# A change to a kernel

A Trainium2 kernel in Tile for eight cores. Each change is traced through the code before it is run; then its result is given, and at the end why.

## The inputs

From the reference program:

~~~python
kernel_name = 'mk_early_fusion_d1_tok_img512_r4_610bca'
~~~

The reference program's inputs, by name, type and shape, before any split over the cores:

~~~text
x: bfloat16 [64, 3, 96, 96]
txt: bfloat16 [64, 77, 128]
L0_tok_W_main: bfloat16 [64, 768]
L0_tok_b_main: bfloat16 [64]
L0_tok_W_sx: bfloat16 [16, 768]
L0_tok_b_sx: bfloat16 [16]
L0_tok_W_sy: bfloat16 [16, 768]
L0_tok_b_sy: bfloat16 [16]
L0_tok_ln_g: bfloat16 [128]
L0_tok_ln_b: bfloat16 [128]
L0_attn_Wq: bfloat16 [128, 512]
L0_attn_Wkv: bfloat16 [128, 1024]
L0_attn_Wo: bfloat16 [512, 128]
L0_attn_bo: bfloat16 [128]
L0_ffn_gate_w: bfloat16 [16, 128]
L0_ffn_expert_bias: bfloat16 [16]
L0_ffn_shared_gate_up: bfloat16 [256, 128]
L0_ffn_shared_down: bfloat16 [128, 128]
L0_ffn_expert_gate_up: bfloat16 [16, 256, 128]
L0_ffn_expert_down: bfloat16 [16, 128, 128]
~~~

## The kernel

This version passes the check below. Lines that stand in the diff are not repeated here, as marked.

~~~python
from concourse import mybir
import concourse.bass as bass
# ... lines 3 to 8 stand in the diff
S = 113
NI = 36
NT = 77
H4 = 4 * S
EPS = 1e-5
def input_shard_spec():
    return {"x": (CORES, None, None, None), "txt": (CORES, None, None)}
def kernel(tc, ins, outs):
# ... lines 17 to 59 stand in the diff
        nc.sync.dma_start_transpose(out=gwT[:], in_=ins["L0_ffn_gate_w"][:, :])
        nc.sync.dma_start_transpose(out=guT[:, :, 4096:4352], in_=ins["L0_ffn_shared_gate_up"][:, :])
# ... lines 62 to 302 stand in the diff
                inc = cc.remote_dma_broadcast_einops(every[hf][:], mine[hf][:], remote_sem=recv, repeat="R p f -> S p R f")
                cc.wait_inc(recv, inc, acquire=[every[hf][:]])
            nc.sync.dma_start(out=out.rearrange("(r g b) s d -> g r (b s) d", g=2, b=4)[hf].rearrange("r (p j) d -> p r (j d)", j=4),
                              in_=every[hf][:])
~~~

## The check

Each version is built for the chip and then run in the instruction-level simulator with its race detector on. The run must end, and the outputs must be finite and agree with the reference within bounds. A version can fail by a data race, a semaphore race, a deadlock, NaN or inf, wrong values, a read of memory that it has not written, or a refusal by the build. The simulator fills memory that was never written with NaN and refuses most reads of bytes that still belong to an earlier tile. Tile gives a tile its slot at its first write; tiles of one tag take their slots in the order in which the code first writes them, while other ready work may be reordered; a deadlock over slots is found when the kernel is built.

## Change 1, to the kernel above

~~~diff
--- before.py
+++ after.py
@@ -3,6 +3,7 @@
 ALU = mybir.AluOpType
 ACT = mybir.ActivationFunctionType
 BF = mybir.dt.bfloat16
+HF = mybir.dt.float16
 F32 = mybir.dt.float32
 AX = mybir.AxisListType
 CORES = ("core_a", "core_b", "hbm")
@@ -17,43 +18,47 @@
     nc = tc.nc
     V, A, P, T = nc.vector, nc.scalar, nc.gpsimd, nc.tensor
     out = outs[0]
-    with tc.sbuf_pool(name="cst", bufs=1) as cst, tc.sbuf_pool(name="wk", bufs=2) as wk:
-        A.preload_act_table_set("natural_log_exp_and_others")
+    with tc.sbuf_pool(name="cst", bufs=1) as cst, tc.sbuf_pool(name="wk", bufs=2) as wk, \
+            tc.psum_pool(name="ps", bufs=1) as ps:
+        mm = lambda shape, dt, name: ps.tile(shape, dt, name=name, tag="mm", bufs=2)
+        pair = lambda tag, name, rows=128: ps.tile([rows, 2, 512], F32, name=name, tag=tag)
         xs = cst.tile([96, 3, 8, 96], BF, name="xs")
-        for h in range(12):
-            eng = nc.sync if h % 2 == 0 else nc.scalar
-            eng.dma_start(out=xs[h * 8:(h + 1) * 8], in_=ins["x"][:, :, h * 8:(h + 1) * 8, :])
-        hT = cst.tile([128, 8, S], BF, name="hT")
-        txT = cst.tile([128, 1, 616], BF, name="txT")
-        txs = cst.tile([128, 1, 16], BF, name="txs")
-        txf = ins["txt"].rearrange("b s d -> (b s) d")
-        nc.sync.dma_start_transpose(out=txT[:, :, 0:608], in_=txf[0:608, :])
-        nc.sync.dma_start_transpose(out=txs[:], in_=txf[600:616, :])
+        xsrc = ins["x"].rearrange("b c (h p) w -> c h b (p w)", p=8)
+        xeng = [nc.sync, nc.scalar, nc.gpsimd]
+        txs = cst.tile([NT, 8, 128], BF, name="txs")
         wst = cst.tile([128, 48, 16], BF, name="wst")
-        P.memset(wst[:], 0.0)
+        V.memset(wst[64:96], 0.0)
+        P.dma_start(out=txs[:], in_=ins["txt"].rearrange("b s d -> s b d"))
+        for c in range(3):
+            dst = xs[:, c].rearrange("q p w -> q (p w)")
+            xeng[c].dma_start(out=dst, in_=xsrc[c])
         wsx = ins["L0_tok_W_sx"].rearrange("o (c x) -> o c x", x=16)
         wsy = ins["L0_tok_W_sy"].rearrange("o (c x) -> o c x", x=16)
-        nc.scalar.dma_start(out=wst[0:64], in_=ins["L0_tok_W_main"].rearrange("o (c x) -> o c x", x=16))
+        nc.sync.dma_start(out=wst[0:64], in_=ins["L0_tok_W_main"].rearrange("o (c x) -> o c x", x=16))
         nc.scalar.dma_start(out=wst[64:80, :, 8:16], in_=wsx[:, :, 0:8])
         nc.scalar.dma_start(out=wst[80:96, :, 0:8], in_=wsx[:, :, 8:16])
-        nc.scalar.dma_start(out=wst[96:112], in_=wsy[:, :, :])
-        nc.scalar.dma_start(out=wst[112:128], in_=wsy[:, :, :])
+        nc.sync.dma_start(out=wst[96:128], in_=wsy.unsqueeze(0).to_broadcast([2, 16, 48, 16]))
+        wq = cst.tile([128, 512], BF, name="wq")
+        wkv = cst.tile([128, 1024], BF, name="wkv")
+        wo = cst.tile([128, 4, 128], BF, name="wo")
+        nc.sync.dma_start(out=wkv[:], in_=ins["L0_attn_Wkv"][:, :])
+        nc.scalar.dma_start(out=wq[:], in_=ins["L0_attn_Wq"][:, :])
+        A.preload_act_table_set("natural_log_exp_and_others")
         vecb = cst.tile([128, 4], BF, name="vecb")
         col = lambda n: ins[n].rearrange("(o u) -> o u", u=1)
+        idf = cst.tile([128, 128], F32, name="idf")
+        P.memset(idf[:], 0.0)
+        P.affine_select(out=idf[:], in_=idf[:], compare_op=ALU.not_equal, fill=1.0, base=0,
+                        pattern=[[-1, 128]], channel_multiplier=1)
         P.dma_start(out=vecb[0:64, 0:1], in_=col("L0_tok_b_main"))
-        P.dma_start(out=vecb[64:80, 0:1], in_=col("L0_tok_b_sx"))
-        P.dma_start(out=vecb[80:96, 0:1], in_=col("L0_tok_b_sx"))
-        P.dma_start(out=vecb[96:112, 0:1], in_=col("L0_tok_b_sy"))
-        P.dma_start(out=vecb[112:128, 0:1], in_=col("L0_tok_b_sy"))
+        P.dma_start(out=vecb[64:96, 0:1], in_=col("L0_tok_b_sx").unsqueeze(0).to_broadcast([2, 16, 1]))
+        P.dma_start(out=vecb[96:128, 0:1], in_=col("L0_tok_b_sy").unsqueeze(0).to_broadcast([2, 16, 1]))
         P.dma_start(out=vecb[:, 1:2], in_=col("L0_tok_ln_g"))
         P.dma_start(out=vecb[:, 2:3], in_=col("L0_tok_ln_b"))
         P.dma_start(out=vecb[:, 3:4], in_=col("L0_attn_bo"))
-        wq = cst.tile([128, 512], BF, name="wq")
-        wkv = cst.tile([128, 1024], BF, name="wkv")
-        wo = cst.tile([128, 4, 128], BF, name="wo")
-        nc.sync.dma_start(out=wq[:], in_=ins["L0_attn_Wq"][:, :])
-        nc.sync.dma_start(out=wkv[:], in_=ins["L0_attn_Wkv"][:, :])
         nc.sync.dma_start(out=wo[:], in_=ins["L0_attn_Wo"].rearrange("(c p) d -> p c d", p=128))
+        ebias = cst.tile([S, 16], BF, name="ebias")
+        nc.sync.dma_start(out=ebias[:], in_=ins["L0_ffn_expert_bias"].rearrange("(u e) -> u e", u=1).to_broadcast([S, 16]))
         gwT = cst.tile([128, 1, 16], BF, name="gwT")
         guT = cst.tile([128, 1, 17 * 256], BF, name="guT")
         dnT = cst.tile([128, 1, 17 * 128], BF, name="dnT")
@@ -62,241 +67,340 @@
         nc.sync.dma_start_transpose(out=dnT[:, :, 2048:2176], in_=ins["L0_ffn_shared_down"][:, :])
         nc.sync.dma_start_transpose(out=guT[:, :, 0:4096], in_=ins["L0_ffn_expert_gate_up"].rearrange("e f d -> (e f) d"))
         nc.sync.dma_start_transpose(out=dnT[:, :, 0:2048], in_=ins["L0_ffn_expert_down"].rearrange("e f d -> (e f) d"))
-        ebias = cst.tile([S, 16], BF, name="ebias")
-        nc.sync.dma_start(out=ebias[:], in_=ins["L0_ffn_expert_bias"].rearrange("(u e) -> u e", u=1).to_broadcast([S, 16]))
-        idf = cst.tile([128, 128], F32, name="idf")
-        P.memset(idf[:], 0.0)
-        P.affine_select(out=idf[:], in_=idf[:], compare_op=ALU.not_equal, fill=1.0, base=0,
-                        pattern=[[-1, 128]], channel_multiplier=1)
-        idb = cst.tile([128, 128], BF, name="idb")
-        V.tensor_copy(idb[:], idf[:])
-        cm = cst.tile([128, 128], BF, name="cm")
-        V.tensor_scalar(cm[:], idf[:], -1.0 / 128, None, ALU.add)
-        om = cst.tile([128, 128], BF, name="om")
-        V.memset(om[:], 1.0 / 128)
-        ones = cst.tile([128, 128], BF, name="ones")
-        V.memset(ones[:], 1.0)
-        epsc = cst.tile([128, 1], F32, name="epsc")
-        V.memset(epsc[:], EPS)
-        vec = cst.tile([128, 4], F32, name="vec")
-        V.tensor_copy(vec[:], vecb[:])
-        vsb = cst.tile([S, 8, 8, 65], BF, name="vsb")
-        V.memset(vsb[:, :, :, 64:65], 1.0)
         selfW = cst.tile([128, 3, 2, 128], BF, name="selfW")
         nX = cst.tile([128, 3, 2, 64], BF, name="nX")
         nY = cst.tile([128, 3, 64], BF, name="nY")
         P.memset(selfW[:], 0.0)
         P.memset(nX[:], 0.0)
         P.memset(nY[:], 0.0)
-        hnT = cst.tile([128, 8, S], BF, name="hnT")
-        h2T = cst.tile([128, 8, S], BF, name="h2T")
-        xnT = cst.tile([128, 8, S], BF, name="xnT")
-        qT = cst.tile([128, 4, 8, S], BF, name="qT")
-        kT = cst.tile([128, 4, 8, S], BF, name="kT")
+        om = cst.tile([128, 128], BF, name="om")
+        V.memset(om[:], 1.0 / 128)
+        epsc = cst.tile([128, 1], F32, name="epsc")
+        V.memset(epsc[:], EPS)
+        idb = cst.tile([128, 128], BF, name="idb")
+        V.tensor_copy(idb[:], idf[:])
+        cm = cst.tile([128, 128], BF, name="cm")
+        V.tensor_scalar(cm[:], idf[:], -1.0 / 128, None, ALU.add)
+        vsb = cst.tile([S, 8, 8, 65], HF, name="vsb")
+        P.memset(vsb[:, :, :, 64:65], 1.0)
+        idh = cst.tile([128, 128], HF, name="idh")
+        P.tensor_copy(idh[:], idf[:])
+        sel = cst.tile([8, 8, S], BF, name="sel")
+        P.tensor_copy(sel[:], idf[0:8, 0:8].unsqueeze(2).to_broadcast([8, 8, S]))
+        hT = cst.tile([128, 8, S], HF, name="hT")
+        hnT = cst.tile([128, 8, S], HF, name="hnT")
+        h2T = cst.tile([128, 8, S], HF, name="h2T")
+        xnT = cst.tile([128, 8, S], HF, name="xnT")
+        qT = cst.tile([128, 4, 8, S], HF, name="qT")
+        kT = cst.tile([128, 4, 8, S], HF, name="kT")
         oT = cst.tile([128, 4, 8, S], BF, name="oT")
         XT = cst.tile([128, 3, 2, 288], BF, name="XT")
-        def ln_core(pool, src, n, dst, gcol=None, bcol=None, view=lambda t: t):
-            cen = pool.tile([128, 512], F32, name="cen", tag="mm", bufs=2)
-            T.matmul(cen[:, 0:n], cm[:], src, start=True, stop=True)
+        def ln_rs(cen, n, mk, bias=0.0):
             sq = wk.tile([128, 512], BF, name="sq", tag="sq")
-            A.activation(sq[:, 0:n], cen[:, 0:n], ACT.Square)
-            var = pool.tile([128, 512], F32, name="var", tag="mm", bufs=2)
+            A.activation(sq[:, 0:n], cen, ACT.Square, bias=bias)
+            var = mk("var")
             T.matmul(var[:, 0:n], om[:], sq[:, 0:n], start=True, stop=True)
             rs = wk.tile([128, 512], F32, name="rs", tag="rs")
             A.activation(rs[:, 0:n], var[:, 0:n], ACT.Ln, bias=epsc[:])
             A.activation(rs[:, 0:n], rs[:, 0:n], ACT.Exp, scale=-0.5)
-            if gcol is None:
-                V.tensor_tensor(dst, view(cen[:, 0:n]), view(rs[:, 0:n]), ALU.mult)
-            else:
-                t = wk.tile([128, 512], BF, name="lnt", tag="lnt")
-                V.scalar_tensor_tensor(t[:, 0:n], cen[:, 0:n], gcol, rs[:, 0:n], ALU.mult, ALU.mult)
-                V.tensor_scalar(dst, t[:, 0:n], bcol, None, ALU.add)
-        with tc.psum_pool(name="ps", bufs=1) as ps:
-            P.tensor_copy(txT[:, 0, 608:616], txs[:, 0, 8:16])
-            txv = txT[:, 0, :].rearrange("p (b s) -> p b s", b=8)
-            P.tensor_copy(hT[:, :, NI:S], txv)
-            for hf in range(2):
-                ln_core(ps, txT[:, 0, hf * 308:(hf + 1) * 308], 308, hnT[:, hf * 4:(hf + 1) * 4, NI:S],
-                        view=lambda t: t.rearrange("p (b s) -> p b s", b=4))
-            wt = ps.tile([128, 3, 2, 128], BF, name="wt", tag="mm", bufs=2)
-            for k in range(6):
-                T.transpose(wt[:, k // 2, k % 2, :], wst[:, k * 8:(k + 1) * 8, :].rearrange("p a b -> p (a b)"), idb[:])
-            V.tensor_copy(selfW[:, :, :, 0:96], wt[:, :, :, 0:96])
-            V.tensor_copy(selfW[:, :, 1, 96:112], wt[:, :, 0, 96:112])
-            V.tensor_copy(selfW[:, :, 0, 112:128], wt[:, :, 1, 112:128])
-            V.tensor_copy(nX[:, :, :, 0:16], wt[:, :, :, 80:96])
-            V.tensor_copy(nX[:, :, :, 48:64], wt[:, :, :, 64:80])
-            V.tensor_copy(nY[:, :, 0:16], wt[:, :, 1, 96:112])
-            V.tensor_copy(nY[:, :, 48:64], wt[:, :, 0, 112:128])
-            for c in range(3):
-                xp = ps.tile([128, 6, 12, 8], BF, name="xp", tag="sc", bufs=3)
-                xr = wk.tile([96, 6, 8, 16], BF, name="xr", tag="xr", bufs=3)
-                V.tensor_copy(xr[:].rearrange("p w y x -> p y w x"), xs[:, c].rearrange("p y (w x) -> p y w x", x=16))
-                for w in range(6):
-                    T.transpose(xp[:, w].rearrange("p a b -> p (a b)"), xr[:, w].rearrange("p y x -> p (y x)"), idb[0:96, 0:96])
-                dst = XT[:, c].rearrange("p s (w h b) -> p w h s b", w=6, h=6)
-                src = xp[:].rearrange("p w (h s) b -> p w h s b", s=2)
-                for s in range(2):
-                    o = dst[:, :, :, s, :]
-                    i = src[:, :, :, s, :]
-                    if s == 0:
-                        V.tensor_copy(o, i)
-                    else:
-                        A.activation(o, i, ACT.Copy)
-            tok = ps.tile([128, 512], F32, name="tok", tag="mm", bufs=2)
-            k = 0
-            for c in range(3):
-                for s in range(2):
-                    T.matmul(tok[:, 0:288], selfW[:, c, s, :], XT[:, c, s, :], start=(k == 0), stop=False, skip_group_check=True)
-                    k += 1
-            tv = tok[:, 0:288].rearrange("p (w h b) -> p w h b", w=6, h=6)
-            for c in range(3):
-                for s in range(2):
-                    T.matmul(tok[64:96, 0:240], nX[:, c, s, 0:32], XT[:, c, s, 48:288], start=False, stop=False, skip_group_check=True)
-                    T.matmul(tok[64:96, 48:288], nX[:, c, s, 32:64], XT[:, c, s, 0:240], start=False, stop=False, skip_group_check=True)
-                xv = XT[:, c].rearrange("p s (w h b) -> p s w h b", w=6, h=6)
-                T.matmul(tv[96:128, :, 0:5, :], nY[:, c, 0:32], xv[:, 0, :, 1:6, :], start=False, stop=False, skip_group_check=True)
-                T.matmul(tv[96:128, :, 1:6, :], nY[:, c, 32:64], xv[:, 1, :, 0:5, :], start=False, stop=(c == 2), skip_group_check=True)
-            tokb = wk.tile([128, 288], BF, name="tokb", bufs=1)
-            A.activation(tokb[:], tok[:, 0:288], ACT.Identity, bias=vec[:, 0:1])
-            hI = wk.tile([128, 288], BF, name="hI", bufs=1)
-            ln_core(ps, tokb[:], 288, hI[:], gcol=vec[:, 1:2], bcol=vec[:, 2:3])
-            perm = lambda t: t.rearrange("p (w h b) -> p b h w", w=6, h=6)
-            for b2 in range(8):
-                pass
-            P.tensor_copy(hT[:, :, 0:NI].rearrange("p b (h w) -> p w h b", h=6), hI[:].rearrange("p (w h b) -> p w h b", w=6, h=6))
-            cen = ps.tile([128, 512], F32, name="cen", tag="mm", bufs=2)
-            T.matmul(cen[:, 0:288], cm[:], hI[:], start=True, stop=True)
-            sq = wk.tile([128, 512], BF, name="sq", tag="sq")
-            A.activation(sq[:, 0:288], cen[:, 0:288], ACT.Square)
-            var = ps.tile([128, 512], F32, name="var", tag="mm", bufs=2)
-            T.matmul(var[:, 0:288], om[:], sq[:, 0:288], start=True, stop=True)
-            rs = wk.tile([128, 512], F32, name="rs", tag="rs")
-            A.activation(rs[:, 0:288], var[:, 0:288], ACT.Ln, bias=epsc[:])
-            A.activation(rs[:, 0:288], rs[:, 0:288], ACT.Exp, scale=-0.5)
+            return rs
+        mk_mm = lambda name: mm([128, 512], F32, name)
+        tp = mm([128, 8, 78], BF, "tp")
+        for b in range(8):
+            T.transpose(tp[:, b, 0:NT], txs[:, b, :], idb[0:NT, 0:NT])
+        V.tensor_copy(hT[:, :, NI:S], tp[:, :, 0:NT])
+        wt = mm([128, 3, 2, 128], BF, "wt")
+        for k in range(6):
+            T.transpose(wt[:, k // 2, k % 2, :], wst[:, k * 8:(k + 1) * 8, :].rearrange("p a b -> p (a b)"), idb[:])
+        A.activation(selfW[:, :, :, 0:96], wt[:, :, :, 0:96], ACT.Copy)
+        V.tensor_copy(selfW[:, :, 1, 96:112], wt[:, :, 0, 96:112])
+        V.tensor_copy(selfW[:, :, 0, 112:128], wt[:, :, 1, 112:128])
+        V.tensor_copy(nX[:, :, :, 0:16], wt[:, :, :, 80:96])
+        V.tensor_copy(nX[:, :, :, 48:64], wt[:, :, :, 64:80])
+        V.tensor_copy(nY[:, :, 0:16], wt[:, :, 1, 96:112])
+        V.tensor_copy(nY[:, :, 48:64], wt[:, :, 0, 112:128])
+        for c in range(3):
+            xr = wk.tile([96, 6, 8, 16], BF, name="xr", tag="xr", bufs=3)
+            V.tensor_copy(xr[:].rearrange("p w y x -> p y w x"), xs[:, c].rearrange("p y (w x) -> p y w x", x=16))
+            xp = ps.tile([128, 6, 12, 8], BF, name="xp", tag=("s1", "s2", "o")[c])
             for w in range(6):
-                V.tensor_tensor(hnT[:, :, 0:NI].rearrange("p b (h w) -> p w h b", h=6)[:, w],
-                                cen[:, w * 48:(w + 1) * 48].rearrange("p (h b) -> p h b", h=6),
-                                rs[:, w * 48:(w + 1) * 48].rearrange("p (h b) -> p h b", h=6), ALU.mult)
-            gdr = [nc.dram_tensor("gdr%d" % i, [16, H4], BF) for i in range(2)]
-            Gb = [cst.tile([128, 16, H4], BF, name="Gb%d" % i) for i in range(2)]
-            for hf in range(2):
-                bs = slice(hf * 4, hf * 4 + 4)
-                hn = hnT[:, bs, :].rearrange("p b s -> p (b s)")
-                for c in range(4):
-                    qp = ps.tile([128, 512], F32, name="qp", tag="mm", bufs=2)
-                    T.matmul(qp[:, 0:H4], wq[:, c * 128:(c + 1) * 128], hn, start=True, stop=True)
-                    A.activation(qT[:, c, bs, :].rearrange("p b s -> p (b s)"), qp[:, 0:H4], ACT.Copy, scale=0.125)
-                    kp = ps.tile([128, 512], F32, name="kp", tag="mm", bufs=2)
-                    T.matmul(kp[:, 0:H4], wkv[:, c * 128:(c + 1) * 128], hn, start=True, stop=True)
-                    V.tensor_copy(kT[:, c, bs, :].rearrange("p b s -> p (b s)"), kp[:, 0:H4])
-                for b in range(hf * 4, hf * 4 + 4):
-                    vp = ps.tile([S, 512], F32, name="vp", tag="mm", bufs=2)
-                    T.matmul(vp[:], hnT[:, b, :], wkv[:, 512:1024], start=True, stop=True)
-                    A.activation(vsb[:, b, :, 0:64], vp[:].rearrange("p (h d) -> p h d", h=8), ACT.Copy)
-                for b in range(hf * 4, hf * 4 + 4):
-                    s1 = ps.tile([S, 2, 512], F32, name="s1", tag="sc", bufs=3)
-                    for c in range(4):
-                        for p in range(2):
-                            r = slice(p * 64, p * 64 + 64)
-                            T.matmul(s1[:, p, c * S:(c + 1) * S], qT[r, c, b, :], kT[r, c, b, :], start=True, stop=True)
-                    nm = wk.tile([S, 2, 4], BF, name="nm", tag="nm")
-                    V.tensor_reduce(nm[:], s1[:, :, 0:H4].rearrange("p a (c k) -> p a c k", c=4), AX.X, ALU.max, negate=True)
-                    dg = wk.tile([S, 2, 4, S], BF, name="dg", tag="dg")
-                    P.tensor_tensor(dg[:].rearrange("p a c q -> p (a c) q"),
-                                    idb[0:S, 0:S].unsqueeze(1).to_broadcast([S, 8, S]),
-                                    nm[:].rearrange("p a c -> p (a c)").unsqueeze(2).to_broadcast([S, 8, S]), ALU.mult)
-                    s2 = ps.tile([S, 2, 512], F32, name="s2", tag="sc", bufs=3)
-                    for c in range(4):
-                        for p in range(2):
-                            r = slice(p * 64, p * 64 + 64)
-                            T.matmul(s2[:, p, c * S:(c + 1) * S], kT[r, c, b, :], qT[r, c, b, :], start=(c == 0), stop=False, skip_group_check=True)
-                    for p in range(2):
-                        T.matmul(s2[:, p, 0:H4], ones[0:S, 0:S], dg[:, p].rearrange("p c q -> p (c q)"), start=False, stop=True, skip_group_check=True)
-                    pt = wk.tile([S, 2, H4], BF, name="pt", tag="pt")
-                    A.activation(pt[:], s2[:, :, 0:H4], ACT.Exp)
-                    o = ps.tile([S, 2, 512], F32, name="o", tag="sc", bufs=3)
-                    for c in range(4):
-                        for p in range(2):
-                            T.matmul(o[:, p, c * 65:(c + 1) * 65], pt[:, p, c * S:(c + 1) * S], vsb[:, b, 2 * c + p, :], start=True, stop=True)
-                    ov = o[:, :, 0:260].rearrange("p a (c d) -> p a c d", c=4)
-                    rc = wk.tile([S, 2, 4], F32, name="rc", tag="rc")
-                    V.reciprocal(rc[:], ov[:, :, :, 64])
-                    on = wk.tile([S, 4, 2, 64], BF, name="on", tag="on")
-                    for p in range(2):
-                        V.tensor_tensor(on[:, :, p, :], ov[:, p, :, 0:64], rc[:, p, :].unsqueeze(2).to_broadcast([S, 4, 64]), ALU.mult)
-                    ot = ps.tile([128, 4, 114], BF, name="ot", tag="mm", bufs=2)
-                    for c in range(4):
-                        T.transpose(ot[:, c, 0:S], on[:, c].rearrange("p a d -> p (a d)"), idb[0:S, 0:S])
-                    A.activation(oT[:, :, b, :], ot[:, :, 0:S], ACT.Copy)
-                ap_ = ps.tile([128, 512], F32, name="ap_", tag="mm", bufs=2)
-                for c in range(4):
-                    T.matmul(ap_[:, 0:H4], wo[:, c, :], oT[:, c, bs, :].rearrange("p b s -> p (b s)"), start=(c == 0), stop=(c == 3))
-                h2 = h2T[:, bs, :].rearrange("p b s -> p (b s)")
-                V.scalar_tensor_tensor(h2, ap_[:, 0:H4], vec[:, 3:4], hT[:, bs, :].rearrange("p b s -> p (b s)"), ALU.add, ALU.add)
-                ln_core(ps, h2, H4, xnT[:, bs, :].rearrange("p b s -> p (b s)"))
-                lg = ps.tile([S, 4, 16], F32, name="lg", tag="mm", bufs=2)
-                for j in range(4):
-                    T.matmul(lg[:, j, :], xnT[:, hf * 4 + j, :], gwT[:, 0, :], start=True, stop=True)
-                ex = wk.tile([S, 4, 16], F32, name="ex")
-                A.activation(ex[:], lg[:], ACT.Exp, scale=-1.0)
-                V.tensor_scalar(ex[:], ex[:], 1.0, None, ALU.add)
-                af = wk.tile([S, 4, 16], F32, name="af")
-                V.reciprocal(af[:], ex[:])
-                rsc = wk.tile([S, 4, 16], F32, name="rsc")
-                V.tensor_tensor(rsc[:], af[:], ebias[:].unsqueeze(1).to_broadcast([S, 4, 16]), ALU.add)
-                m8 = wk.tile([S, 4, 8], F32, name="m8")
-                for j in range(4):
-                    V.max(m8[:, j, :], rsc[:, j, :])
-                gt = wk.tile([S, 4, 16], F32, name="gt")
-                V.tensor_tensor(gt[:], rsc[:], m8[:, :, 2:3].to_broadcast([S, 4, 16]), ALU.is_ge)
-                V.tensor_tensor(gt[:], gt[:], af[:], ALU.mult)
-                gs = wk.tile([S, 4], F32, name="gs")
-                V.tensor_reduce(gs[:], gt[:], AX.X, ALU.add)
-                V.tensor_scalar(gs[:], gs[:], 1e-9, None, ALU.add)
-                gr = wk.tile([S, 4], F32, name="gr")
-                V.reciprocal(gr[:], gs[:])
-                gb = wk.tile([S, 4, 16], BF, name="gb")
-                V.tensor_tensor(gb[:], gt[:], gr[:].unsqueeze(2).to_broadcast([S, 4, 16]), ALU.mult)
-                gtp = ps.tile([16, 4, 114], BF, name="gtp", tag="mm", bufs=2)
-                for j in range(4):
-                    T.transpose(gtp[:, j, 0:S], gb[:, j, :], idb[0:S, 0:S])
-                gts = wk.tile([16, H4], BF, name="gts")
-                V.tensor_copy(gts[:].rearrange("p (j s) -> p j s", j=4), gtp[:, :, 0:S])
-                nc.sync.dma_start(out=gdr[hf][:, :], in_=gts[:])
-                for q4 in range(4):
-                    nc.sync.dma_start(out=Gb[hf][:, q4 * 4:q4 * 4 + 4, :],
-                                      in_=gdr[hf][q4 * 4:q4 * 4 + 4, :].unsqueeze(0).to_broadcast([128, 4, H4]))
+                T.transpose(xp[:, w].rearrange("p a b -> p (a b)"), xr[:, w].rearrange("p y x -> p (y x)"), idb[0:96, 0:96])
+            dst = XT[:, c].rearrange("p s (b h w) -> p s w h b", w=6, h=6)
+            src = xp[:].rearrange("p w (h s) b -> p s w h b", s=2)
+            V.tensor_copy(dst[:, 0], src[:, 0])
+            A.activation(dst[:, 1], src[:, 1], ACT.Copy)
+        vec = cst.tile([128, 4], F32, name="vec")
+        P.tensor_copy(vec[:], vecb[:])
+        gcm = cst.tile([128, 128], HF, name="gcm")
+        P.tensor_scalar(gcm[:], cm[:], vec[:, 1:2], None, ALU.mult)
+        tok = mm([128, 512], F32, "tok")
+        k = 0
+        for c in range(3):
+            for s in range(2):
+                T.matmul(tok[:, 0:288], selfW[:, c, s, :], XT[:, c, s, :], start=(k == 0), stop=False, skip_group_check=True)
+                k += 1
+        tx = tok[:, 0:288].rearrange("p (r w) -> p r w", w=6)
+        ty = tok[:, 0:288].rearrange("p (b r) -> p b r", b=8)
+        for c in range(3):
+            xx = XT[:, c].rearrange("p s (r w) -> p s r w", w=6)
+            xy = XT[:, c].rearrange("p s (b r) -> p s b r", b=8)
+            T.matmul(tx[64:96, :, 0:5], nX[:, c, 0, 0:32], xx[:, 0, :, 1:6], start=False, stop=False, skip_group_check=True)
+            T.matmul(ty[96:128, :, 0:30], nY[:, c, 0:32], xy[:, 0, :, 6:36], start=False, stop=False, skip_group_check=True)
+            T.matmul(tx[64:96, :, 1:6], nX[:, c, 0, 32:64], xx[:, 0, :, 0:5], start=False, stop=False, skip_group_check=True)
+            T.matmul(ty[96:128, :, 6:36], nY[:, c, 32:64], xy[:, 1, :, 0:30], start=False, stop=False, skip_group_check=True)
+            T.matmul(tx[64:96, :, 0:5], nX[:, c, 1, 0:32], xx[:, 1, :, 1:6], start=False, stop=False, skip_group_check=True)
+            T.matmul(tx[64:96, :, 1:6], nX[:, c, 1, 32:64], xx[:, 1, :, 0:5], start=False, stop=(c == 2), skip_group_check=True)
+        cb = mm([128, 4], F32, "cb")
+        T.matmul(cb[:, 0:1], cm[:], vecb[:, 2:3], start=True, stop=True)
+        cbv = cst.tile([128, 1], F32, name="cbv")
+        V.tensor_copy(cbv[:], cb[:, 0:1])
+        tokb = wk.tile([128, 288], HF, name="tokb", bufs=1)
+        A.activation(tokb[:], tok[:, 0:288], ACT.Identity, bias=vec[:, 0:1])
+        cen = mk_mm("cen")
+        T.matmul(cen[:, 0:288], cm[:], tokb[:], start=True, stop=True)
+        rs = ln_rs(cen[:, 0:288], 288, mk_mm)
+        t1 = wk.tile([128, 288], HF, name="t1", bufs=1)
+        V.tensor_tensor(t1[:], cen[:, 0:288], rs[:, 0:288], ALU.mult)
+        P.tensor_scalar(hT[:, :, 0:NI], t1[:].rearrange("p (b r) -> p b r", b=8), vec[:, 1:2], vec[:, 2:3], ALU.mult, ALU.add)
+        cen = mk_mm("cen")
+        T.matmul(cen[:, 0:288], gcm[:], t1[:], start=True, stop=True)
+        rs = ln_rs(cen[:, 0:288], 288, mk_mm, bias=cbv[:])
+        V.scalar_tensor_tensor(hnT[:, :, 0:NI], cen[:, 0:288].rearrange("p (b r) -> p b r", b=8), cbv[:],
+                               rs[:, 0:288].rearrange("p (b r) -> p b r", b=8), ALU.add, ALU.mult)
+        for hf in range(2):
+            bs = slice(hf * 4, hf * 4 + 4)
+            cen = ps.tile([128, 512], F32, name="cent", tag=("s1", "s2")[hf])
+            T.matmul(cen[:, 0:308], cm[:], hT[:, bs, NI:S], start=True, stop=True)
+            rs = ln_rs(cen[:, 0:308], 308, lambda name: ps.tile([128, 512], F32, name=name, tag="o"))
+            V.tensor_tensor(hnT[:, bs, NI:S], cen[:, 0:308].rearrange("p (b s) -> p b s", b=4),
+                            rs[:, 0:308].rearrange("p (b s) -> p b s", b=4), ALU.mult)
+        tags = ("s1", "s2", "o")
+        n = 0
+        for c in range(4):
+            for w, dstT in ((wq, qT), (wkv, kT)):
+                pp = pair(tags[n % 3], "qk")
+                n += 1
+                for hf in range(2):
+                    T.matmul(pp[:, hf, 0:308], w[:, c * 128:(c + 1) * 128], hnT[:, hf * 4:hf * 4 + 4, NI:S], start=True, stop=True)
+                o = dstT[:, c, :, NI:S].rearrange("p (a b) s -> p a b s", a=2)
+                i = pp[:, :, 0:308].rearrange("p a (b s) -> p a b s", b=4)
+                if w is wq:
+                    A.activation(o, i, ACT.Copy, scale=0.125)
+                else:
+                    V.tensor_copy(o, i)
+        for c2 in range(2):
+            for w, dstT in ((wq, qT), (wkv, kT)):
+                pp = pair(tags[n % 3], "qk")
+                n += 1
+                for k in range(2):
+                    c = c2 * 2 + k
+                    T.matmul(pp[:, k, 0:288], w[:, c * 128:(c + 1) * 128], hnT[:, :, 0:NI], start=True, stop=True)
+                o = dstT[:, c2 * 2:c2 * 2 + 2, :, 0:NI]
+                i = pp[:, :, 0:288].rearrange("p a (b s) -> p a b s", b=8)
+                if w is wq:
+                    A.activation(o, i, ACT.Copy, scale=0.125)
+                else:
+                    V.tensor_copy(o, i)
+        gdr = [nc.dram_tensor("gdr%d" % i, [16, H4], BF) for i in range(2)]
+        Gb = [cst.tile([128, 16, H4], BF, name="Gb%d" % i) for i in range(2)]
+        st = {}
+        def do_v(b):
+            vp = mm([S, 512], F32, "vp")
+            T.matmul(vp[:], hnT[:, b, :], wkv[:, 512:1024], start=True, stop=True)
+            A.activation(vsb[:, b, :, 0:64], vp[:].rearrange("p (h d) -> p h d", h=8), ACT.Copy)
+        def do_s1(b):
+            s1 = pair("s1", "s1", S)
+            for c in range(4):
+                for p in range(2):
+                    r = slice(p * 64, p * 64 + 64)
+                    T.matmul(s1[:, p, c * S:(c + 1) * S], qT[r, c, b, :], kT[r, c, b, :], start=True, stop=True)
+            nm = wk.tile([S, 8], BF, name="nm", tag="nm")
+            st["nm", b] = nm
+            st["s1", b] = s1
+        def do_red(b):
+            V.tensor_reduce(st["nm", b][:].rearrange("q (a c) -> q a c", a=2),
+                            st["s1", b][:, :, 0:H4].rearrange("p a (c k) -> p a c k", c=4), AX.X, ALU.max, negate=True)
+        def do_nmt(b):
+            nmp = mm([8, 114], BF, "nmp")
+            T.transpose(nmp[:, 0:S], st["nm", b][:], idb[0:S, 0:S])
+            nms = wk.tile([8, S], BF, name="nms", tag="nms")
+            V.tensor_copy(nms[:], nmp[:, 0:S])
+            st["nms", b] = nms
+        def do_s2(b):
+            s2 = pair("s2", "s2", S)
+            for c in range(4):
+                for p in range(2):
+                    r = slice(p * 64, p * 64 + 64)
+                    T.matmul(s2[:, p, c * S:(c + 1) * S], kT[r, c, b, :], qT[r, c, b, :], start=(c == 0), stop=False, skip_group_check=True)
+            st["s2", b] = s2
+        def do_exp(b):
+            s2 = st["s2", b]
+            for c in range(4):
+                for p in range(2):
+                    T.matmul(s2[:, p, c * S:(c + 1) * S], sel[:, p * 4 + c, :], st["nms", b][:], start=False, stop=(c == 3), skip_group_check=True)
+            pt = wk.tile([S, 2, H4], HF, name="pt", tag="pt")
+            A.activation(pt[:], s2[:, :, 0:H4], ACT.Exp)
+            st["pt", b] = pt
+        def do_pv(b):
+            o = pair("o", "o", S)
+            pt = st["pt", b]
+            for c in range(4):
+                for p in range(2):
+                    T.matmul(o[:, p, c * 65:(c + 1) * 65], pt[:, p, c * S:(c + 1) * S], vsb[:, b, 2 * c + p, :], start=True, stop=True)
+            st["o", b] = o
+        def do_norm(b):
+            ov = st["o", b][:, :, 0:260].rearrange("p a (c d) -> p a c d", c=4)
+            rc = wk.tile([S, 2, 4], F32, name="rc", tag="rc")
+            V.reciprocal(rc[:], ov[:, :, :, 64])
+            on = wk.tile([S, 4, 2, 64], BF, name="on", tag="on")
+            V.tensor_tensor(on[:].rearrange("q c p d -> q p c d"), ov[:, :, :, 0:64],
+                            rc[:].unsqueeze(3).to_broadcast([S, 2, 4, 64]), ALU.mult)
+            st["on", b] = on
+        def do_ot(b):
+            ot = mm([128, 4, 114], BF, "ot")
+            for c in range(4):
+                T.transpose(ot[:, c, 0:S], st["on", b][:, c].rearrange("p a d -> p (a d)"), idb[0:S, 0:S])
+            A.activation(oT[:, :, b, :], ot[:, :, 0:S], ACT.Copy)
+        def chain(hf, mk):
+            bs = slice(hf * 4, hf * 4 + 4)
+            ap_ = mk("ap_")
+            for c in range(4):
+                T.matmul(ap_[:, 0:H4], wo[:, c, :], oT[:, c, bs, :].rearrange("p b s -> p (b s)"), start=(c == 0), stop=(c == 3))
+            h2 = h2T[:, bs, :].rearrange("p b s -> p (b s)")
+            V.scalar_tensor_tensor(h2, ap_[:, 0:H4], vec[:, 3:4], hT[:, bs, :].rearrange("p b s -> p (b s)"), ALU.add, ALU.add)
+            yield
+            cen = mk("cen")
+            T.matmul(cen[:, 0:H4], cm[:], h2, start=True, stop=True)
+            rs = ln_rs(cen[:, 0:H4], H4, mk)
+            V.tensor_tensor(xnT[:, bs, :].rearrange("p b s -> p (b s)"), cen[:, 0:H4], rs[:, 0:H4], ALU.mult)
+            yield
+            lg = mk("lg")
+            lv = lg[0:S, 0:64].rearrange("p (j e) -> p j e", j=4)
+            for j in range(4):
+                T.matmul(lv[:, j, :], xnT[:, hf * 4 + j, :], gwT[:, 0, :], start=True, stop=True)
+            ex = wk.tile([S, 4, 16], F32, name="ex")
+            A.activation(ex[:], lv, ACT.Exp, scale=-1.0)
+            yield
+            V.tensor_scalar(ex[:], ex[:], 1.0, None, ALU.add)
+            af = wk.tile([S, 4, 16], F32, name="af")
+            V.reciprocal(af[:], ex[:])
+            rsc = wk.tile([S, 4, 16], F32, name="rsc")
+            V.tensor_tensor(rsc[:], af[:], ebias[:].unsqueeze(1).to_broadcast([S, 4, 16]), ALU.add)
+            m8 = wk.tile([S, 4, 8], F32, name="m8")
+            for j in range(4):
+                V.max(m8[:, j, :], rsc[:, j, :])
+            gt = wk.tile([S, 4, 16], F32, name="gt")
+            V.tensor_tensor(gt[:], rsc[:], m8[:, :, 2:3].to_broadcast([S, 4, 16]), ALU.is_ge)
+            V.tensor_tensor(gt[:], gt[:], af[:], ALU.mult)
+            gs = wk.tile([S, 4], F32, name="gs")
+            V.tensor_reduce(gs[:], gt[:], AX.X, ALU.add)
+            V.tensor_scalar(gs[:], gs[:], 1e-9, None, ALU.add)
+            gr = wk.tile([S, 4], F32, name="gr")
+            V.reciprocal(gr[:], gs[:])
+            gb = wk.tile([S, 4, 16], BF, name="gb")
+            V.tensor_tensor(gb[:], gt[:], gr[:].unsqueeze(2).to_broadcast([S, 4, 16]), ALU.mult)
+            yield
+            gtp = ps.tile([16, 4, 114], BF, name="gtp", tag=mk.tag, bufs=mk.bufs)
+            for j in range(4):
+                T.transpose(gtp[:, j, 0:S], gb[:, j, :], idb[0:S, 0:S])
+            gts = wk.tile([16, H4], BF, name="gts")
+            V.tensor_copy(gts[:].rearrange("p (j s) -> p j s", j=4), gtp[:, :, 0:S])
+            nc.sync.dma_start(out=gdr[hf][:, :], in_=gts[:])
+            for q4 in range(4):
+                nc.sync.dma_start(out=Gb[hf][:, q4 * 4:q4 * 4 + 4, :],
+                                  in_=gdr[hf][q4 * 4:q4 * 4 + 4, :].unsqueeze(0).to_broadcast([128, 4, H4]))
+            yield
+        class Mk:
+            def __init__(self, tag, bufs):
+                self.tag, self.bufs = tag, bufs
+            def __call__(self, name):
+                return ps.tile([128, 512], F32, name=name, tag=self.tag, bufs=self.bufs)
+        class MkPair:
+            tag, bufs = "o", 1
+            def __init__(self):
+                self.n = 0
+            def __call__(self, name):
+                if self.n == 0:
+                    self.t = pair("o", "chb")
+                self.n += 1
+                return self.t[:, self.n % 2, :]
+        chA = chain(0, Mk("mm", 2))
+        chB = chain(1, MkPair())
+        do_s1(0)
+        do_red(0)
+        do_v(0)
+        do_v(1)
+        for t in range(10):
+            if t < 8:
+                do_nmt(t)
+                if t + 1 < 8:
+                    do_s1(t + 1)
+                do_s2(t)
+                if t + 1 < 8:
+                    do_red(t + 1)
+                do_exp(t)
+            if 1 <= t <= 8:
+                do_pv(t - 1)
+                do_norm(t - 1)
+            if 2 <= t:
+                do_ot(t - 2)
+            if t + 2 < 8:
+                do_v(t + 2)
+            if t >= 5:
+                next(chA, None)
         every = [cst.tile([S, 8, 512], BF, name="every%d" % i) for i in range(2)]
         mine = [cst.tile([S, 512], BF, name="mine%d" % i) for i in range(2)]
-        with tc.psum_pool(name="pf", bufs=3) as pf:
-            for hf in range(2):
-                bs = slice(hf * 4, hf * 4 + 4)
-                xn = xnT[:, bs, :].rearrange("p b s -> p (b s)")
-                h2 = h2T[:, bs, :].rearrange("p b s -> p (b s)")
-                acc = pf.tile([S, 4, 128], F32, name="acc", bufs=2)
-                tokcols = lambda ap, j: ap.rearrange("p (t j) -> p j t", j=4)[:, j, :]
+        tokcols = lambda ap, j: ap.rearrange("p (t j) -> p j t", j=4)[:, j, :]
+        cnt = [0]
+        order = [16] + list(range(16))
+        def gate_up(hf, e, xu, tag):
+            xn = xnT[:, hf * 4:hf * 4 + 4, :].rearrange("p b s -> p (b s)")
+            gu = pair(tag, "gu")
+            T.matmul(gu[:, 0, 0:H4], guT[:, 0, e * 256:e * 256 + 128], xn, start=True, stop=True)
+            T.matmul(gu[:, 1, 0:H4], guT[:, 0, e * 256 + 128:e * 256 + 256], xu, start=True, stop=True)
+            sg = wk.tile([128, H4], BF, name="sg", tag="sg", bufs=4)
+            A.activation(sg[:], gu[:, 0, 0:H4], ACT.Silu)
+            hm = wk.tile([128, H4], BF, name="hm", tag="hm", bufs=4)
+            V.tensor_tensor(hm[:], gu[:, 1, 0:H4], sg[:], ALU.mult)
+            return hm
+        def down(acc, hm, e, last):
+            for j in range(4):
+                T.matmul(acc[:, j, :], tokcols(hm[:], j), dnT[:, 0, e * 128:(e + 1) * 128], start=False, stop=last, skip_group_check=True)
+        for _ in range(3):
+            next(chB)
+        xgp = {}
+        def mk_xg(hf, e):
+            xn = xnT[:, hf * 4:hf * 4 + 4, :].rearrange("p b s -> p (b s)")
+            eng = P if e % 2 else V
+            xg = wk.tile([128, H4], HF, name="xg", tag="xgp" if e % 2 else "xgv", bufs=16 if e % 2 else 4)
+            eng.tensor_tensor(xg[:], xn, Gb[hf][:, e, :], ALU.mult)
+            xgp[hf, e] = xg
+        seq = [(hf, e) for hf in range(2) for e in order]
+        accs = [None, None]
+        pend = []
+        for n, (hf, e) in enumerate(seq):
+            if e == 16:
+                accs[hf] = mm([S, 4, 128], F32, "acc")
+                h2 = h2T[:, hf * 4:hf * 4 + 4, :].rearrange("p b s -> p (b s)")
                 for j in range(4):
-                    T.matmul(acc[:, j, :], tokcols(h2, j), idb[:], start=(j == 0), stop=False, skip_group_check=True)
-                for n, e in enumerate([16] + list(range(16))):
-                    gp = pf.tile([128, 512], F32, name="gp")
-                    up = pf.tile([128, 512], F32, name="up")
-                    T.matmul(gp[:, 0:H4], guT[:, 0, e * 256:e * 256 + 128], xn, start=True, stop=True)
-                    if e < 16:
-                        xg = wk.tile([128, H4], BF, name="xg", tag="xg", bufs=4)
-                        eng = P if e % 2 else V
-                        eng.tensor_tensor(xg[:], xn, Gb[hf][:, e, :], ALU.mult)
-                        xu = xg[:]
-                    else:
-                        xu = xn
-                    T.matmul(up[:, 0:H4], guT[:, 0, e * 256 + 128:e * 256 + 256], xu, start=True, stop=True)
-                    sg = wk.tile([128, H4], BF, name="sg", tag="sg", bufs=4)
-                    A.activation(sg[:], gp[:, 0:H4], ACT.Silu)
-                    hm = wk.tile([128, H4], BF, name="hm", tag="hm", bufs=4)
-                    V.tensor_tensor(hm[:], up[:, 0:H4], sg[:], ALU.mult)
-                    for j in range(4):
-                        T.matmul(acc[:, j, :], tokcols(hm[:], j), dnT[:, 0, e * 128:(e + 1) * 128], start=False, stop=(n == 16), skip_group_check=True)
-                A.activation(mine[hf][:], acc[:].rearrange("p j d -> p (j d)"), ACT.Copy)
+                    T.matmul(accs[hf][:, j, :], tokcols(h2, j), idh[:], start=(j == 0), stop=False, skip_group_check=True)
+                xu = xnT[:, hf * 4:hf * 4 + 4, :].rearrange("p b s -> p (b s)")
+            else:
+                mk_xg(hf, e)
+                xu = xgp[hf, e][:]
+            tag = ("s1", "s2")[n % 2] if n < 6 else ("s1", "s2", "o")[n % 3]
+            hm = gate_up(hf, e, xu, tag)
+            pend.append((hf, e, hm))
+            if n in (1, 3):
+                next(chB, None)
+            if len(pend) > 2:
+                h_, e_, m_ = pend.pop(0)
+                down(accs[h_], m_, e_, e_ == order[-1])
+                if e_ == order[-1]:
+                    A.activation(mine[h_][:], accs[h_][:].rearrange("p j d -> p (j d)"), ACT.Copy)
+        for h_, e_, m_ in pend:
+            down(accs[h_], m_, e_, e_ == order[-1])
+        A.activation(mine[1][:], accs[1][:].rearrange("p j d -> p (j d)"), ACT.Copy)
         for hf in range(2):
             with tc.collective(replica_groups=[list(range(8))], shared_outs=[every[hf][:]], sems=1) as cc:
                 (recv,) = cc.sems
~~~

### Trace

1. Hunks in order.
- Constants: `HF` (float16) is added.
- Setup: one PSUM pool `ps` for the whole kernel, with `mm` (2 bufs) and pairs under `s1`, `s2`, `o`. `xs` loads as three DMAs, `txs` is loaded untransposed, and only `wst[64:96]` is cleared. Bias loads become broadcasts.
- Tokenizer: `XT` columns become (b h w). Layer norm is folded through `gcm` and `cbv`.
- Attention: q/k go through pairs, `sel`/`nms` replace `dg`/`ones`, and work is pipelined over `t`.
- Chains: generators `chA` (tag `mm`) and `chB` (tag `o`).
- FFN: one loop over 34 (hf, e) with `pend`, `xgp`, and tags `s1/s2/o`.

2. PSUM space. `mm` tiles are at most 2048 B, so two banks. Each pair is `[rows, 2, 512]` F32, 4096 B, so two banks for each of three tags with one buf. The sum 2 + 6 = 8 equals the bank count. The `pf` pool is removed.

3. Unwritten bytes in `wst`? Rows 0:64 come from `W_main`. Rows 64:96 are cleared, then half-filled by two DMAs. Rows 96:128 come from the `[2, 16, 48, 16]` broadcast, 32 rows in (2,16) order, matching the two former loads. Every byte is written before the `wt` transposes. `vecb` rows 0:64, 64:96 and 96:128 of column 0 are filled likewise.

4. DMA shapes. `xs[:, c]` is `[96, 768]` and `xsrc[c]` is `[12, 8, 768]`. Counts agree at 73728, and row q = h*8+b as before. Source and destination ranks differ, here and in the two broadcasts. The Trainium skill does not say a copy must have equal ranks; it treats each side's access pattern separately. This is residual risk, not a finding.

5. Odd transposes. `tp[:, b, 0:NT]` starts at b*156 bytes, a multiple of 4. A count of 77 leaves a last unpaired slot, and the Trainium skill's PSUM page says it is paired with zero. That zero lands in column 77, which is padding of the 78 and is never read. `nmp` `[8, 114]` with 113 written pads the same way.

6. Neighbour taps. `tx` splits columns as (b h) by w, so `tx[64:96, :, 0:5]` takes `xx[..., 1:6]`, the w+1 patch with `nX` 0:32, as before. `ty` splits 36 as (h w), so 0:30 takes 6:36, h+1, with half 0. The opposite taps mirror these. The first of the six full matmuls starts the bank over all quadrants, so the strided accumulations add to set bits.

7. Folded norm. `t1` is the normalised value and the token is g*t1 + beta. `gcm` scales row k of `cm` by g_k, so the product is the centred g*t1. `cbv` is the centred beta. `Square` takes `bias=cbv`, and `scalar_tensor_tensor` computes (cen + cbv)*rs. The algebra closes. `gcm` and `hT` on GpSimd read SBUF only: `cm`, `t1`, `vec`.

8. `mm` slots here: tp, wt, tok, cb, cen, var, cen, var share two slots. tok's is freed by `tokb`, cb's by the `cbv` copy. The second cen reads `t1`, which does not depend on it. No cycle.

9. Query/key pairs: 8 tiles plus 4, tag by `n % 3`. For c=0 the q pair goes in `s1` and the k pair in `s2`. Each half is 308 columns in its own bank. Columns 36:113 come from the first loop and 0:36 from the second, covering qT and kT.

10. Softmax pipeline. Prologue: s1(0), red(0), v(0), v(1). At t=0: nmt(0), s1(1), s2(0), red(1), exp(0). At t=4: nmt(4), s1(5), s2(4), red(5), exp(4), pv(3), norm(3), ot(2), v(6). At t=9: ot(7). s1(t+1) needs red(t), issued one trip earlier; s2(t) needs exp(t-1); o(t-1) needs norm(t-2). All point backward.

11. `sel[k, i, :]` is 1 where k = i, so `sel[:, p*4+c, :]` times `nms` adds row p*4+c of negated maxima to every key row. `nm` is filled as (a c) with a = p, so the indices agree. Each bank starts at c=0. Later columns overwrite where bits are clear, then the `sel` products accumulate.

12. Row tiles: do `sel` matmuls collide with `s2`? The removed `ones[0:S, 0:S]` used 113 rows. `sel` has K=8 at partition 0, in the first row group, and for p=1 it writes bank 1, last written from rows 64:128. The Trainium skill's PSUM page makes simultaneous writes from different row tiles into one bank a collision. The queue ends s2(c3,p0), s2(c3,p1), sel(c0,p0), sel(c0,p1). sel(c0,p0) shares rows with s2(c3,p0), so it must follow it. sel(c0,p1) shares rows with sel(c0,p0) and follows that. s2(c3,p1) can run beside s2(c3,p0) with equal length, and the TensorE page has matmuls start and end in program order. A full 113-column matmul thus separates the bank-1 writers, so overlap is unlikely in time. No semaphore orders them, though, so a structural detector could object. This stays open.

13. Chain A: five steps at t=5..9. At t=5 `do_ot(3)` precedes `ap_`, so `oT` for 0..3 is written. At t=9 `gtp` and `Gb[0]` are issued, before the first `mk_xg(0, 0)`. Chain B runs three steps before the loop, with ap_, cen, var, lg in halves 1, 0, 1, 0 of one `o` pair. Each reuse follows the reader of the previous content. n=1 does the gate arithmetic and n=3 `gtp` in `o`, after `ex` has read `lg`. `Gb[1]` is issued at n=3 and first read at n=18.

14. FFN. Tags for n=0..5 are s1/s2, then s1, s2, o from n=6, so `o` first returns at n=8, after `gtp`. `pend` holds three at most against four `hm` bufs. (0, 15) at n=16 is popped at n=18 with stop, then `mine[0]` is copied. acc0 and acc1 take the two `mm` slots. After n=33 two remain, (1,14) and (1,15); the tail adds both and then copies `mine[1]`. All 17 experts are counted.

15. Operand legality. Transposes keep dtype: BF into BF throughout. Matmuls pair BF with HF in places (`cm` with `hT`, `guT` with `xnT`); the Trainium skill does not forbid it. VectorE takes one PSUM input each time. Values in HF are normalised or bounded, and exponentials are of arguments near or below zero.

16. Weighing. No arithmetic, slot or coverage fault was found. The riskiest new access is `sel` writing bank 1 from a different row tile. Step 12 finds overlap unlikely in time there and leaves the point open. Next come the rank-mismatched DMAs and the mixed 16-bit matmuls. The forecast is a pass, with a bank conflict as the likeliest alternative.

Verdict before the run: it passes the check (chance of passing: 63 in 100).

### Result

The version passed the check.

## Why change 1 passed

A near version deadlocked:

~~~text
concourse.bass_interp.DeadlockException: Deadlock detected!
Tile var_873 (needed by I-874, InstMatmult from kernel.py::102) is waiting for a slot of tag 'o' of pool 'ps' (bufs=1); all of that tag's slots are held by cen_869.
Tile gu_1071 (needed by I-1072, InstMatmult from kernel.py::350) is waiting for a slot of tag 's1' of pool 'ps' (bufs=1); all of that tag's slots are held by gu_1032.
Tile gu_1084 (needed by I-1085, InstMatmult from kernel.py::350) is waiting for a slot of tag 's2' of pool 'ps' (bufs=1); all of that tag's slots are held by gu_1045.
If the tiles on a line above must be live at the same time, raise bufs= for their tag or give some of them another tag.
[cut]
~~~

From that version to this one:

~~~diff
--- before.py
+++ after.py
@@ -316,6 +316,15 @@
             def __call__(self, name):
                 return ps.tile([128, 512], F32, name=name, tag=self.tag, bufs=self.bufs)
+        class MkPair:
+            tag, bufs = "o", 1
+            def __init__(self):
+                self.n = 0
+            def __call__(self, name):
+                if self.n == 0:
+                    self.t = pair("o", "chb")
+                self.n += 1
+                return self.t[:, self.n % 2, :]
         chA = chain(0, Mk("mm", 2))
-        chB = chain(1, Mk("o", 1))
+        chB = chain(1, MkPair())
         do_s1(0)
         do_red(0)
~~~

The place that could most easily break is the second chain's layer norm. `tensor_tensor` reads `cen` only after `ln_rs` has produced `rs`, and `ln_rs` writes `var` before that. So `cen` and `var` must be live together.

The near version drew both from `Mk("o", 1)`: one slot of tag `o`. Its message says `var_873` waits for that slot and `cen_869` holds it. `cen` is freed only after a reader that needs `var`, so the cycle closes on every schedule. The two `gu` lines name only earlier `gu` tiles as holders; that they follow from the `o` cycle is likely, not shown.

In the passing version `self.t = pair("o", "chb")` takes one slot once, and `return self.t[:, self.n % 2, :]` hands out its 512-column halves. `ap_`, `cen`, `var`, `lg` fall in halves 1, 0, 1, 0. `var` reuses half 1 after `h2` has consumed `ap_`; `lg` reuses half 0 after `cen` has been read. `gtp` then takes a fresh `o` tile, needing only the last read of `lg`. The first chain uses `Mk("mm", 2)`, which has two slots. The rule, that a single-slot tag cannot hold two tiles alive together, comes from the message and the check's text.

The trace in hindsight. The forecast was right. Step 13 decides it: it places the four chain tiles in halves 1, 0, 1, 0 of one `o` pair and orders each reuse. It does not say that separate tiles would deadlock, and step 16 ranks `sel` as the riskiest place instead.

Step 4 is false in "the two broadcasts": three new ones differ in rank, those of `wsy`, `L0_tok_b_sx` and `L0_tok_b_sy`. Step 10's list for t=0 leaves out `do_v(2)`, which `if t + 2 < 8` also issues there.

The pass settles that build and simulator accept these DMAs, the mixed 16-bit matmuls and the `sel` row tiles; the chip is not run. Step 15's "normalised or bounded" is a guess for `hT` and `h2T`, which hold raw text tokens and residual sums. Its "near or below zero" does not cover every exponential: `ex` is `Exp` of negated logits, whose sign the code does not bound.

To carry over. When a helper draws its PSUM tiles from a tag with one slot, list the tiles that still have a read to come when the next is first written; two live together need two slots, another tag for one of them, or halves of one tile as here.
